# A change to a kernel

A Trainium2 kernel in raw Bass. Each change is traced through the code before it is run; then its result is given, and at the end why.

## The inputs

The reference program's inputs, by name, type and shape:

~~~text
x: float32 [12500, 256]
src: int32 [200000]
dst: int32 [200000]
L0_gnn_W_neigh: float32 [256, 256]
L0_gnn_W_self: float32 [256, 256]
L0_gnn_b_self: float32 [256]
L1_gnn_W0: float32 [256, 256]
L1_gnn_al0: float32 [4, 64]
L1_gnn_ar0: float32 [4, 64]
L1_gnn_b0: float32 [256]
L1_gnn_W1: float32 [256, 256]
L1_gnn_al1: float32 [4, 64]
L1_gnn_ar1: float32 [4, 64]
L1_gnn_b1: float32 [256]
~~~

## The kernel

This version passes the check below. Parts that the changes do not touch are left out, as marked.

~~~python
from contextlib import ExitStack
import concourse.bass as bass
from concourse import mybir
F32 = mybir.dt.float32
I32 = mybir.dt.int32
ACT = mybir.ActivationFunctionType
ALU = mybir.AluOpType
AX = mybir.AxisListType
P = 128
NODES, D, EDGES = 12500, 256, 200000
HEADS, HD = 4, 64
NT = -(-NODES // P)
NPAD = NT * P
LAST_ROWS = NODES - (NT - 1) * P
# ... lines 15 to 22 stand in the diff
ROWS = HEADS * CT
WIN = 2 * P
AW = HEADS * (HD + 1)
ROW = AW + 2 * HEADS
ACC_TILES = NT + 2
GROUP, HALF = 14, 7
NG = NT // GROUP
SB = 3
SLOPE = 0.2
LN_EPS = 1e-5
# ... lines 33 to 39 stand in the diff
    with ctx:
        def sb(name, shape, dt=F32):
            return ctx.enter_context(nc.sbuf_tensor(name, shape, dt))
        def pb(name, shape):
            return ctx.enter_context(nc.psum_tensor(name, shape, F32))
        def sem(name):
            return ctx.enter_context(nc.semaphore(name))
# ... lines 47 to 54 left out
                def _(sp):
                    for handle in shared.values():
                        sp.sem_clear(handle)
# ... lines 58 to 70 left out
        slots = sb("slots", [P, SLOTS, CT, ROW])
        onehot = sb("onehot", [P, SB, QT, WIN])
        src_t = sb("src_t", [P, NCH * CT], I32)
        negrel = sb("negrel", [P, NCH * CT])
        idx = sb("idx", [P, SLOTS, CT], I32)
# ... lines 76 to 81 left out
        before = sb("before", [P, P])
# ... lines 83 to 93 left out
        bias = [sb(f"bias{i}", [P, D]) for i in range(3)]
# ... lines 95 to 97 left out
        el_cols = sb("el_cols", [P, ROWS])
# ... lines 99 to 109 left out
        rescale = sb("rescale", [P, HEADS])
# ... lines 111 to 113 left out
        rstd = sb("rstd", [P, NT])
# ... lines 115 to 120 stand in the diff
        flat = slots[:, :, :, :].rearrange("p a b c -> p (a b c)")
        H = HALF * D
        in_a = flat[:, 0:2 * H].rearrange("p (s t d) -> p s t d", s=2, t=HALF)
# ... lines 124 to 126 left out
        lhs = hot[:, 0:1024].rearrange("p (s c) -> p s c", s=2)
        tmp_a = hot[:, 1024:1536].rearrange("p (s c) -> p s c", s=2)
        tmp_b = hot[:, 1536:2048].rearrange("p (s c) -> p s c", s=2)
        accf = acc[:, :]
        def acc_cols(tile, lo, n):
            return accf[:, bass.ds(tile * AW + lo, n)]
        pair = [pb(f"pair{i}", [P, 2, 512]) for i in range(2)]
        ps_x = pb("ps_x", [P, 512])
        ps_w = pb("ps_w", [P, 512])
        ps_c = pb("ps_c", [P, 512])
        ps_d = pb("ps_d", [P, 512])
# ... lines 138 to 163 left out
            def _(dve):
                nc.vector.memset(attn[0][:, :, :], 0.0).then_inc(s_wzero, 1)
                nc.vector.memset(attn[1][:, :, :], 0.0).then_inc(s_wzero, 1)
# ... lines 167 to 234 left out
        def edge_buf(n, dt=F32):
            v = accf[0:NCH, cols[0]:cols[0] + n]
            cols[0] += n
            return v if dt is F32 else v.bitcast(dt)
        d_i = edge_buf(CE + 2, I32)
# ... lines 240 to 246 left out
        b_first = edge_buf(QUADS, I32)
        b_last = edge_buf(QUADS, I32)
# ... lines 249 to 271 stand in the diff
                sp.dma_start(d_i[whole:whole + 1, 0:rest + 1],
                             dst[whole * CE - 1:EDGES].unsqueeze(0)).then_inc(s_eload, 16)
# ... lines 274 to 280 stand in the diff
                V = nc.vector
                step = [0]
                def then(ins):
                    step[0] += 1
                    ins.then_inc(s_ev, 1)
# ... lines 286 to 292 stand in the diff
                V.tensor_scalar(pen_f, start_f, NEG, None, ALU.mult)
                V.tensor_scalar(same_f, start_f[:, 0:CE], -1.0, 1.0, ALU.mult, ALU.add)
# ... lines 295 to 387 left out
        with nc.Block() as block:
            @block.gpsimd
            def _(pool):
                pool.memset(in_a[:, :, :, :], 0.0).then_inc(s_xz, 1)
# ... lines 392 to 394 left out
                def load(g, half, last=False):
                    half_load(sp, x, in_a, g, half, s_x[half], last)
# ... lines 397 to 438 left out
            def _(act):
                def half_relu(g, half, wait_store):
# ... lines 441 to 447 left out
                    for j in range(HALF):
                        nc.scalar.activation(in_b[:, half, j, :], in_a[:, half, j, :], ACT.Relu,
                                             bias=nbias[:, t0 + j:t0 + j + 1],
# ... lines 451 to 457 left out
        def aggregate(name, table, gat):
# ... lines 459 to 467 left out
            s["rows"] = [sem(f"{name}_rows{i}") for i in range(SLOTS)]
            if gat:
                sm("tables", SLOTS)
                for n in ("el_cols", "el_rows", "fwd_local", "bwd_local", "tile_last", "tile_first", "tile_ends",
                          "carry_old", "carry_fwd", "carry_bwd", "carry_rows", "in_left", "in_right",
                          "fwd", "bwd", "seg_max", "e", "e_max", "leaky", "old_e", "old_leaky", "old_arg",
                          "arg", "weights", "w_cols", "r_row", "rm1", "r_cols", "rescale", "rescaled",
                          "scaled"):
                    sm(n)
            with nc.Block() as block:
                @block.vector
                def _(dve):
                    nc.vector.memset(accf, 0.0)
                    if not gat:
                        nc.vector.memset(slots[:, :, :, D:D + 1], 1.0)
# ... lines 483 to 497 stand in the diff
                            if not peeled:
                                sp.wait_ge(s["sums"], QUADS * (n0 + n) - QUADS * SLOTS + 1)
                            sp.dma_start(idx[:, k, :], src_t[:, bass.ds(n * CT, CT)]).then_inc(s["idx"][k], 16)
                            if gat:
# ... lines 502 to 505 left out
                                sp.dma_start(er[:, k, :], er_rows[bass.ds(n, 1), :, :]
                                             .rearrange("c h (t p) -> (c h t) p", p=P)).then_inc(s["tables"][k], 16)
                                sp.dma_start(chain_pen[:, k, :], chain_tab[bass.ds(n, 1), :]
                                             .broadcast_to([HEADS, 2 * CT])).then_inc(s["tables"][k], 16)
                        for k in range(SLOTS):
                            load(0, k, True)
# ... lines 512 to 524 stand in the diff
                                    pool.wait_ge(s["sums"], QUADS * (n0 + n) - QUADS * SLOTS + q + 1)
                                    pool.sem_inc(pool_turn, 1)
                                for t in range(q * QT, q * QT + QT):
# ... lines 528 to 530 left out
                                    ).then_inc(s["rows"][k], 16)
                        for k in range(SLOTS):
                            gather(0, k, True)
# ... lines 534 to 539 stand in the diff
                        def one_hot(g, k, q, free):
# ... lines 541 to 544 left out
                            for t in range(QT):
                                col = n * CT + q * QT + t
                                nc.scalar.activation(onehot[:, b, t, :], lanes[:, :], ACT.Abs,
                                                     bias=negrel[:, bass.ds(col, 1)]).then_inc(s["wz0"], 1)
# ... lines 549 to 559 stand in the diff
                            nc.scalar.activation(wrow[:, :], wexp[:, :], ACT.Exp).then_inc(s["weights"], 1)
                        def chunk(g, k, nth=None, more=True):
# ... lines 562 to 569 stand in the diff
                                if gat:
                                    weigh(n0 + n + 1)
                                one_hot(g1, k1, 1, free(5))
                                one_hot(g1, k1, 2, free(6))
# ... lines 574 to 593 stand in the diff
                            pe.wait_ge(s["onehot"], qn + 1)
                            if gat:
                                pe.wait_ge(s["scaled"], qn + 1)
                            else:
                                pe.wait_ge(s["rows"][k], 16 * CT * g + 16 * CT)
# ... lines 599 to 604 stand in the diff
                                                    slots[:, k, q * QT + t, 0:cols_in],
                                                    start=(t == 0), stop=(t == QT - 1))
                            last.then_inc(s["sums"], 1)
                        def el_rows(n):
                            pe.wait_ge(s["el_cols"], n + 1)
                            pe.sem_inc(pe_turn, 1)
                            T.transpose(ps_x[0:ROWS, 0:P], el_cols[:, :], ident[:, :]).then_inc(s["el_rows"], 1)
                        def tile_ends(n):
                            pe.wait_ge(s["tile_last"], n + 1)
                            pe.wait_ge(s["tile_first"], n + 1)
                            pe.sem_inc(pe_turn, 1)
                            T.matmul(ps_c[0:HEADS, 0:2 * CT], head_mask[:, :],
                                     ends[:, :, :].rearrange("p a t -> p (a t)"),
                                     start=True, stop=True).then_inc(s["tile_ends"], 1)
# ... lines 619 to 624 left out
                        def w_cols(n):
                            pe.wait_ge(s["weights"], n + 1)
                            pe.sem_inc(pe_turn, 1)
                            T.transpose(ps_w[:, 0:ROWS], wrow[:, 0:P], ident[0:ROWS, 0:ROWS]).then_inc(s["w_cols"], 1)
                            T.matmul(ps_c[0:1, 128:128 + HEADS], wrow[:, P:P + 1], first_rows[:, :],
                                     start=True, stop=True).then_inc(s["r_row"], 1)
                        def r_cols(k, n):
                            pe.wait_ge(s["rm1"], n + 1)
                            pe.wait_ge(s["onehot"], QUADS * n + 1)
                            T.matmul(ps_d[:, 0:HEADS], onehot[0:1, (QUADS * k) % SB, 0, 0:P], rm1[:, :],
                                     start=True, stop=True).then_inc(s["r_cols"], 1)
                        def chunk(g, k, nth=None, more=True):
# ... lines 637 to 654 stand in the diff
                            el_rows(n0)
                            tile_ends(n0)
                            carry_rows(n0)
                            w_cols(n0)
# ... lines 659 to 673 stand in the diff
                            base = dve.value_load(base_row[0:1, bass.ds(QUADS * (SLOTS * g + k) + q, 1)],
                                                  min_val=0, max_val=NT)
                            dve.wait_ge(s["sums"], qn + 1)
# ... lines 677 to 680 left out
                            to = accf[:, bass.ds(base * AW, 2 * AW)].rearrange("p (w c) -> p w c", w=2)[:, :, 0:cols_in]
                            V.tensor_tensor(to, to, pair[q % 2][:, :, 0:cols_in], ALU.add).then_inc(s["added"], 1)
                        def scans(k, left, right, out_f, out_b, done_f, done_b):
                            V.tensor_tensor_scan(out_f[:, :], pen[:, k, 0:P], ps_x[0:ROWS, 0:P], left,
# ... lines 685 to 693 stand in the diff
                                            ALU.mult).then_inc(s["tile_last"], 1)
                            dve.wait_ge(s["bwd_local"], n + 1)
                            V.tensor_scalar(ends[:, 1, :], tile_mask[:, :], scan_b[:, 0:1], None,
                                            ALU.mult).then_inc(s["tile_first"], 1)
                        def carries(k, n, peeled=False):
                            dve.wait_ge(s["tile_ends"], n + 1)
# ... lines 700 to 742 left out
                        def r_minus_1(n):
                            dve.wait_ge(s["r_row"], n + 1)
                            V.tensor_scalar(rm1[:, :], ps_c[0:1, 128:128 + HEADS], 1.0, None,
                                            ALU.subtract).then_inc(s["rm1"], 1)
                        def rescale_acc(g, k, n, peeled=False):
# ... lines 748 to 750 left out
                            V.tensor_scalar(rescale[:, :], ps_d[:, 0:HEADS], 1.0, None, ALU.add).then_inc(s["rescale"], 1)
# ... lines 752 to 755 left out
                            V.tensor_tensor(v, v, rescale[:, :].unsqueeze(2).broadcast_to([P, HEADS, HD + 1]),
                                            ALU.mult).then_inc(s["rescaled"], 1)
                        def chunk(g, k, more=True, first=False):
                            n = n0 + SLOTS * g + k
# ... lines 760 to 765 stand in the diff
                                carries(k1, n + 1)
                            add(g, k, 1, first)
                            if more:
                                exponents(k1, n + 1)
# ... lines 770 to 783 stand in the diff
                            for q in range(QUADS):
                                scale(0, q, n0)
                            r_minus_1(n0)
# ... lines 787 to 797 stand in the diff
                        V = nc.vector
# ... lines 799 to 802 left out
                        dve.wait_ge(b0_, 3 * rnd + 1)
                        V.tensor_scalar(row_f, row_f, 2.0, float(NT), ALU.add, ALU.min).then_inc(b0_, 1)
                        dve.wait_ge(b0_, 3 * rnd + 2)
                        V.tensor_copy(base_row[:, :], row_f).then_inc(b0_, 1)
# ... lines 807 to 813 stand in the diff
                @block.gpsimd
                def _(pool):
                    pool.iota(lane_i, [[1, WIN]], base=0, channel_multiplier=0).then_inc(s_back, 1)
                    pool.wait_ge(s_back, 1)
                    pool.tensor_copy(lanes[:, :], lane_i)
                @block.sync
                def _(sp):
                    sp.dma_start(base_row[:, :], base_tab.rearrange("c q -> (c q)").unsqueeze(0)).then_inc(s_back_d, 16)
                    sp.wait_ge(s_back_d, 16 * back_count[0])
# ... lines 823 to 831 left out
        with nc.Block() as block:
# ... lines 833 to 853 left out
            def _(pe):
                pe.wait_ge(s_deg, 1)
                nc.tensor.matmul(ps_x[:, 0:NT], before[:, :], deg[:, :], start=True, stop=True).then_inc(s_cum, 1)
                nc.tensor.matmul(ps_w[:, 0:NT], ones[:, :], deg[:, :], start=True, stop=True).then_inc(s_cum, 1)
        s_in = [sem(f"s_in{i}") for i in range(2)]
        s_mean = sem("s_mean")
# ... lines 860 to 866 stand in the diff
        s_mv = sem("s_mv")
# ... lines 868 to 870 left out
        with nc.Block() as block:
            @block.sync
            def _(sp):
                def load(g, half, last=False, peeled=False):
                    if not peeled:
                        sp.wait_ge(s_x1o[half], 16 * g)
                    half_load(sp, x, in_a, g, half, s_in[half], last)
                    half_load(sp, h0_tab, in_b, g, half, s_in[half], False)
# ... lines 879 to 897 left out
            def _(dve):
                V = nc.vector
                def mean(g, j, first):
# ... lines 901 to 914 stand in the diff
                    dve.wait_ge(s_st, g * GROUP + GROUP)
# ... lines 916 to 919 left out
                    V.tensor_copy(mv[:, bass.ds(g * GROUP, GROUP), :], mvg[:, :, :]).then_inc(s_mv, 1)
                mean(0, 0, True)
                mean(0, 1, True)
# ... lines 923 to 932 stand in the diff
                with dve.Fori(1, NG - 1) as g:
# ... lines 934 to 936 left out
            def _(pe):
                T = nc.tensor
                def transposes(g, j, first, last):
# ... lines 940 to 945 left out
                    to = pair[j % 2][:, 0, :]
# ... lines 947 to 952 left out
                def products(g, j, first):
# ... lines 954 to 960 stand in the diff
                                        (wnT if c < 2 else wsT)[:, c % 2, :], start=(c == 0), stop=(c == 3))
                    last.then_inc(s_mm, 1)
                def group(g, first, last=False):
                    for j in range(GROUP):
                        nxt = (g, j + 1) if j + 1 < GROUP else (g + 1, 0)
                        if not (last and j == GROUP - 1):
                            transposes(*nxt, first and j + 1 < GROUP, last)
                        products(g, j, first)
                transposes(0, 0, True, False)
                group(0, True)
# ... lines 971 to 976 stand in the diff
                    for j in range(GROUP):
# ... lines 978 to 988 left out
            def _(act):
                nc.scalar.activation(rstd[:, :], mv[:, :, 1], ACT.Sqrt, bias=eps_c[:, 0:1]).then_inc(s_sq, 1)
            @block.vector
            def _(dve):
                dve.wait_ge(s_sq, 1)
                nc.vector.reciprocal(rstd[:, :], rstd[:, :]).then_inc(s_sq, 1)
                dve.wait_ge(s_sq, 2)
                nc.vector.scalar_tensor_tensor(out=nbias[:, :], in0=mv[:, :, 0], scalar=-1.0, in1=rstd[:, :],
                                               op0=ALU.mult, op1=ALU.mult)
                nc.vector.memset(z_out, 1.0)
        def gat_output(dve, act, s, b, g, j, first, to):
            pass
        def node_stage(name, norm, layer, final):
# ... lines 1002 to 1005 left out
            s_load = [stage_sem(f"node_load{i}") for i in range(2)]
# ... lines 1007 to 1012 stand in the diff
                    def load(g, half):
                        half_load(sp, x1_tab if norm else hin_tab, in_a, g, half, s_load[half], False)
                        if final:
                            half_load(sp, x1_tab, in_b, g, half, s_load[half], False)
# ... lines 1017 to 1046 left out
                def _(act):
# ... lines 1048 to 1060 left out
                    def z_copy(g, j, first):
# ... lines 1062 to 1066 left out
                        to = z_out[:, j // HALF, j % HALF, 0:AW].rearrange("p (h d) -> p h d", h=HEADS)[:, :, 0:HD]
                        nc.scalar.activation(to, zp[:, 0:D].rearrange("p (h d) -> p h d", h=HEADS),
                                             ACT.Copy).then_inc(s["z"], 1)
                    def group(g, first, last=False):
                        for j in range(GROUP):
                            if not (last and j >= GROUP - ahead):
# ... lines 1073 to 1082 stand in the diff
                    group(NG - 1, False, last=True)
                @block.vector
                def _(dve):
                    V = nc.vector
# ... lines 1087 to 1107 stand in the diff
                        dve.wait_ge(s["exp"], t + 1)
                        if not final and not first and j % HALF == 0:
                            dve.wait_ge(s_hout[j // HALF], 16 * g)
                        to = acc_cols(t, 0, D) if final else in_b[:, j // HALF, j % HALF, :]
                        e = V.scalar_tensor_tensor(out=tmp_a[:, j % 2, :] if final else to, in0=tmp_b[:, j % 2, :],
                                                   scalar=-1.0, in1=tmp_a[:, j % 2, :], op0=ALU.add, op1=ALU.max)
                        if final:
                            e.then_inc(s["elu"], 1)
                            dve.wait_ge(s["elu"], t + 1)
                            V.tensor_tensor(to, tmp_a[:, j % 2, :], in_b[:, j // HALF, j % HALF, :],
# ... lines 1118 to 1129 stand in the diff
                        dve.wait_ge(s["z"], t + 1)
                        if not first:
# ... lines 1132 to 1135 left out
                        V.tensor_copy(z_out[:, j // HALF, j % HALF, AW:ROW], zp[:, D:D + 2 * HEADS]).then_inc(s["zel"], 1)
                        V.tensor_copy(er_stage[:, j, :], zp[:, D + HEADS:D + 2 * HEADS]).then_inc(s["zer"], 1)
# ... lines 1138 to 1158 stand in the diff
                        T = nc.tensor
                        def transposes(g, j, first):
                            t = g * GROUP + j
                            pe.wait_ge(s["h"], t + 1)
                            if not (first and j < 2):
                                pe.wait_ge(s["cp"], t - 1)
                            for c in range(2):
                                last = T.transpose(pair[j % 2][:, 0, c * P:c * P + P],
                                                   in_b[:, j // HALF, j % HALF, c * P:c * P + P], ident[:, :])
                            last.then_inc(s["tr"], 1)
                        def products(g, j, first):
# ... lines 1170 to 1176 left out
                                                start=(c == 0), stop=(c == 1))
# ... lines 1178 to 1188 stand in the diff
                            pool.wait_ge(s["pos"], g + 1)
                            pool.wait_ge(s["zer"], g * GROUP + GROUP)
                            pool.sem_inc(pool_turn, 1)
                            for j in range(GROUP):
                                pool.indirect_dma_start(
# ... lines 1194 to 1201 stand in the diff
        same = accf[0:NCH, CE * HEADS:CE * HEADS + CE]
# ... lines 1203 to 1210 left out
                def _(sp):
                    sp.dma_start(val, er_start.rearrange("(c e) h -> c (e h)", e=CE)).then_inc(s_l, 16)
                    sp.dma_start(same, same_tab).then_inc(s_l, 16)
                    for h in range(HEADS):
                        sp.wait_ge(s_f, h + 1)
                        sp.dma_start(er_rows[:, h, :], filled[:, h, :]).then_inc(s_o, 16)
                    sp.wait_ge(s_o, 16 * HEADS)
                @block.gpsimd
                def _(pool):
                    pool.indirect_dma_start(er_init[:, :], None, z_tab,
                                            bass.IndirectOffsetOnAxis(ap=first_dst[:, 0:1], axis=0)).then_inc(s_g, 16)
                @block.vector
                def _(dve):
                    dve.wait_ge(s_l, 32)
                    dve.wait_ge(s_g, 16)
                    for h in range(HEADS):
                        nc.vector.tensor_tensor_scan(filled[:, h, :], same, val[:, h:CE * HEADS:HEADS],
                                                     er_init[:, AW + HEADS + h:AW + HEADS + h + 1],
                                                     ALU.mult, ALU.add).then_inc(s_f, 1)
# ... lines 1230 to 1236 left out
            def _(dve):
                nc.vector.memset(z_out, 1.0).then_inc(s_ones, 1)
# ... lines 1239 to 1260 left out
~~~

## The check

Each version is built for the chip and then run in the instruction-level simulator with its race detector on. The run must end, and the outputs must be finite and agree with the reference within bounds. A version can fail by a data race, a semaphore race, a deadlock, NaN or inf, wrong values, a read of memory that it has not written, or a refusal by the build. The simulator fills memory that was never written with NaN and refuses most reads of bytes that still belong to an earlier tile.

## Change 1, to the kernel above

~~~diff
--- before.py
+++ after.py
@@ -15,8 +15,10 @@
 CT = 16
 CE = CT * P
 SLOTS = 3
-NCH = -(-EDGES // (CE * SLOTS)) * SLOTS
+NCH = -(-EDGES // CE)
 ITER = NCH // SLOTS
+TAIL = NCH % SLOTS
+USES = [ITER + (k < TAIL) for k in range(SLOTS)]
 EPAD = NCH * CE
 QUADS, QT = 4, 4
 QE = QT * P
@@ -33,7 +35,7 @@
 NEG = -1e30
 PAD_NODE = NPAD - 1
 NOWHERE = EPAD
-assert NT == NG * GROUP and NCH <= P and PAD_NODE >= NODES
+assert TAIL and NT == NG * GROUP and NCH == EDGES // CE + 1 <= P and EDGES % QE and PAD_NODE >= NODES
 def gnn_kernel(nc, x, src, dst, w_neigh, w_self, b_self,
                w0, al0, ar0, b0, w1, al1, ar1, b1, out):
     ctx = ExitStack()
@@ -115,6 +117,7 @@
         nbias = sb("nbias", [P, NT])
         deg_inv = sb("deg_inv", [P, NT])
         deg = sb("deg", [P, NT])
+        w_inv = sb("w_inv", [P, NT * HEADS])
         er_stage = sb("er_stage", [P, GROUP, HEADS])
         pos_stage = sb("pos_stage", [P, GROUP], I32)
         er_init = sb("er_init", [NCH, ROW])
@@ -249,23 +252,25 @@
         span_i = edge_buf(QUADS, I32)
         span_f = edge_buf(QUADS)
         span_m = edge_buf(1)
+        d_last = edge_buf(QUADS, I32)
         whole, rest = EDGES // CE, EDGES % CE
         s_pad = sem("s_pad")
         s_eload = sem("s_eload")
         s_ev = sem("s_ev")
         s_estore = sem("s_estore")
-        zero_view = accf[:, 16384:16384 + CE * HEADS * NCH // P]
+        zero_view = accf[:, 16384:16384 + EPAD * HEADS // P]
         with nc.Block() as block:
             @block.vector
             def _(dve):
                 nc.vector.memset(d_i, PAD_NODE).then_inc(s_pad, 1)
+                nc.vector.memset(d_last, PAD_NODE).then_inc(s_pad, 1)
                 nc.vector.memset(s_i, 0).then_inc(s_pad, 1)
                 nc.vector.memset(zero_view, 0.0).then_inc(s_pad, 1)
                 dve.wait_ge(s_pad, 1)
                 nc.vector.memset(d_i[0:1, 0:1], -1).then_inc(s_pad, 1)
             @block.sync
             def _(sp):
-                sp.wait_ge(s_pad, 4)
+                sp.wait_ge(s_pad, 5)
                 rows = bass.AP(tensor=dst.tensor, offset=CE - 1, ap=[[CE, whole - 1], [1, CE + 2]])
                 sp.dma_start(d_i[1:whole, :], rows).then_inc(s_eload, 16)
                 sp.dma_start(d_i[0:1, 1:CE + 2], dst[0:CE + 1].unsqueeze(0)).then_inc(s_eload, 16)
@@ -274,7 +279,15 @@
                 sp.dma_start(s_i[0:whole, :], src[0:whole * CE].rearrange("(c e) -> c e", e=CE)).then_inc(s_eload, 16)
                 sp.dma_start(s_i[whole:whole + 1, 0:rest], src[whole * CE:EDGES].unsqueeze(0)).then_inc(s_eload, 16)
                 sp.dma_start(er_start.rearrange("(p e) h -> p (e h)", p=P), zero_view).then_inc(s_eload, 16)
-                sp.wait_ge(s_eload, 96)
+                with nc.allow_non_contiguous_dma(reason="an edge per quad, once"):
+                    sp.dma_start(d_last[0:whole, :], bass.AP(tensor=dst.tensor, offset=QE - 1,
+                                                             ap=[[CE, whole], [QE, QUADS]])).then_inc(s_eload, 16)
+                    sp.dma_start(d_last[whole:whole + 1, 0:rest // QE],
+                                 bass.AP(tensor=dst.tensor, offset=whole * CE + QE - 1,
+                                         ap=[[CE, 1], [QE, rest // QE]])).then_inc(s_eload, 16)
+                sp.dma_start(d_last[whole:whole + 1, rest // QE:rest // QE + 1],
+                             dst[EDGES - 1:EDGES].unsqueeze(0)).then_inc(s_eload, 16)
+                sp.wait_ge(s_eload, 144)
         with nc.Block() as block:
             @block.vector
             def _(dve):
@@ -286,7 +299,7 @@
                     dve.wait_ge(s_ev, step[0])
                 V.tensor_copy(s_f, s_i)
                 V.tensor_single_scalar(b_first, d_i[:, 1:1 + CE:QE], 7, op=ALU.logical_shift_right)
-                V.tensor_single_scalar(b_last, d_i[:, QE:CE + 1:QE], 7, op=ALU.logical_shift_right)
+                V.tensor_single_scalar(b_last, d_last, 7, op=ALU.logical_shift_right)
                 V.tensor_copy(first_dst[:, :], d_i[:, 1:2])
                 then(V.tensor_copy(d_f, d_i))
                 then(V.tensor_tensor(start_f, d_f[:, 0:CE + 1], d_f[:, 1:CE + 2], ALU.not_equal))
@@ -483,15 +496,10 @@
                 @block.gpsimd
                 def _(pool):
                     pool.memset(carry[:, :], NEG)
-            def body(fn, first, steady, last):
-                for k in range(SLOTS):
-                    first(k)
-                return fn
             with nc.Fori(0, rounds) as rnd:
                 with nc.Block() as block:
                     @block.sync
                     def _(sp):
-                        turn0 = sp.snap(rnd * ITER)
                         n0 = sp.snap(rnd * NCH)
                         def load(g, k, peeled):
                             n = SLOTS * g + k
@@ -512,13 +520,15 @@
                         with sp.Fori(1, ITER) as g:
                             for k in range(SLOTS):
                                 load(g, k, False)
+                        for k in range(TAIL):
+                            load(ITER, k, False)
                     @block.gpsimd
                     def _(pool):
-                        turn0 = pool.snap(rnd * ITER)
+                        turn0 = [pool.snap(rnd * u) for u in USES]
                         n0 = pool.snap(rnd * NCH)
                         def gather(g, k, peeled):
                             n = SLOTS * g + k
-                            pool.wait_ge(s["idx"][k], 16 * (turn0 + g) + 16)
+                            pool.wait_ge(s["idx"][k], 16 * (turn0[k] + g) + 16)
                             pool.sem_inc(pool_turn, 1)
                             for q in range(QUADS):
                                 if not peeled:
@@ -534,6 +544,8 @@
                         with pool.Fori(1, ITER) as g:
                             for k in range(SLOTS):
                                 gather(g, k, False)
+                        for k in range(TAIL):
+                            gather(ITER, k, False)
                     @block.scalar
                     def _(act):
                         n0 = act.snap(rnd * NCH)
@@ -549,11 +561,6 @@
                             act.wait_ge(s["wz0"], CT * (n0 + n) + q * QT + QT)
                             nc.scalar.activation(onehot[:, b, :, :], onehot[:, b, :, :], ACT.Relu,
                                                  bias=one_c[:, 0:1], scale=-1.0).then_inc(s["onehot"], 1)
-                        def pack_el(g, k, n):
-                            act.wait_ge(s["rows"][k], 16 * CT * g + 16 * CT)
-                            nc.scalar.activation(el_cols[:, :].rearrange("p (h t) -> p h t", h=HEADS),
-                                                 slots[:, k, :, AW:AW + HEADS].rearrange("p t h -> p h t"),
-                                                 ACT.Copy).then_inc(s["el_cols"], 1)
                         def weigh(n):
                             act.wait_ge(s["arg"], n + 1)
                             act.wait_ge(s["old_arg"], n + 1)
@@ -562,8 +569,6 @@
                             n = SLOTS * g + k
                             g1, k1 = (g, k + 1) if k + 1 < SLOTS else (g + 1, 0)
                             free = (lambda i: None) if nth is None else (lambda i: nth * QUADS + i)
-                            if more and gat:
-                                pack_el(g1, k1, n0 + n + 1)
                             one_hot(g, k, 3, free(3))
                             if more:
                                 one_hot(g1, k1, 0, free(4))
@@ -574,20 +579,19 @@
                         for q in range(3):
                             one_hot(0, 0, q, q)
                         if gat:
-                            pack_el(0, 0, n0)
                             weigh(n0)
                         for k in range(SLOTS):
                             chunk(0, k, nth=k)
-                        with act.Fori(1, ITER - 1) as g:
+                        with act.Fori(1, ITER) as g:
                             for k in range(SLOTS):
                                 chunk(g, k)
-                        for k in range(SLOTS):
-                            chunk(ITER - 1, k, more=(k + 1 < SLOTS))
+                        for k in range(TAIL):
+                            chunk(ITER, k, more=(k + 1 < TAIL))
                     @block.tensor
                     def _(pe):
                         T = nc.tensor
                         n0 = pe.snap(rnd * NCH)
-                        def quad(g, k, q, nth):
+                        def quad(g, k, q, nth, between=None):
                             n = SLOTS * g + k
                             qn = QUADS * (n0 + n) + q
                             b = (QUADS * k + q) % SB
@@ -599,6 +603,8 @@
                             if nth is None or nth * QUADS + q >= 2:
                                 pe.wait_ge(s["added"], qn - 1)
                             for w in range(2):
+                                if w and between:
+                                    between()
                                 for t in range(QT):
                                     last = T.matmul(pair[q % 2][:, w, 0:cols_in],
                                                     onehot[:, b, t, w * P:w * P + P],
@@ -637,18 +643,12 @@
                             n = n0 + SLOTS * g + k
                             g1, k1 = (g, k + 1) if k + 1 < SLOTS else (g + 1, 0)
                             more = more and gat
-                            if more:
-                                el_rows(n + 1)
-                            quad(g, k, 0, nth)
-                            if more:
-                                tile_ends(n + 1)
-                            quad(g, k, 1, nth)
+                            quad(g, k, 0, nth, (lambda: el_rows(n + 1)) if more else None)
+                            quad(g, k, 1, nth, (lambda: tile_ends(n + 1)) if more else None)
                             if more:
                                 carry_rows(n + 1)
                             quad(g, k, 2, nth)
-                            if more:
-                                w_cols(n + 1)
-                            quad(g, k, 3, nth)
+                            quad(g, k, 3, nth, (lambda: w_cols(n + 1)) if more else None)
                             if more:
                                 r_cols(k1, n + 1)
                         if gat:
@@ -659,15 +659,15 @@
                             r_cols(0, n0)
                         for k in range(SLOTS):
                             chunk(0, k, nth=k)
-                        with pe.Fori(1, ITER - 1) as g:
+                        with pe.Fori(1, ITER) as g:
                             for k in range(SLOTS):
                                 chunk(g, k)
-                        for k in range(SLOTS):
-                            chunk(ITER - 1, k, more=(k + 1 < SLOTS))
+                        for k in range(TAIL):
+                            chunk(ITER, k, more=(k + 1 < TAIL))
                     @block.vector
                     def _(dve):
                         V = nc.vector
-                        turn0 = dve.snap(rnd * ITER)
+                        turn0 = [dve.snap(rnd * u) for u in USES]
                         n0 = dve.snap(rnd * NCH)
                         def add(g, k, q, first):
                             qn = QUADS * (n0 + SLOTS * g + k) + q
@@ -685,9 +685,14 @@
                                                  ALU.add, ALU.max).then_inc(s[done_f], 1)
                             V.tensor_tensor_scan(out_b[:, P - 1::-1], pen[:, k, P:0:-1], ps_x[0:ROWS, P - 1::-1], right,
                                                  ALU.add, ALU.max).then_inc(s[done_b], 1)
+                        def pack_el(g, k, n):
+                            dve.wait_ge(s["rows"][k], 16 * CT * g + 16 * CT)
+                            V.tensor_copy(el_cols[:, :].rearrange("p (h t) -> p h t", h=HEADS),
+                                          slots[:, k, :, AW:AW + HEADS].rearrange("p t h -> p h t")
+                                          ).then_inc(s["el_cols"], 1)
                         def local_maxima(g, k, n):
                             dve.wait_ge(s["el_rows"], n + 1)
-                            dve.wait_ge(s["tables"][k], 48 * (turn0 + g) + 48)
+                            dve.wait_ge(s["tables"][k], 48 * (turn0[k] + g) + 48)
                             scans(k, NEG, NEG, scan_f, scan_b, "fwd_local", "bwd_local")
                             dve.wait_ge(s["fwd_local"], n + 1)
                             V.tensor_scalar(ends[:, 0, :], tile_mask[:, :], scan_f[:, P - 1:P], None,
@@ -760,6 +765,7 @@
                             g1, k1 = (g, k + 1) if k + 1 < SLOTS else (g + 1, 0)
                             more = more and gat
                             if more:
+                                pack_el(g1, k1, n + 1)
                                 local_maxima(g1, k1, n + 1)
                             add(g, k, 0, first)
                             if more:
@@ -770,14 +776,15 @@
                             add(g, k, 2, first)
                             if more:
                                 scale(k1, 0, n + 1)
+                                r_minus_1(n + 1)
                                 scale(k1, 1, n + 1)
-                                r_minus_1(n + 1)
+                            add(g, k, 3, first)
+                            if more:
                                 scale(k1, 2, n + 1)
                                 scale(k1, 3, n + 1)
-                            add(g, k, 3, first)
-                            if more:
                                 rescale_acc(g1, k1, n + 1)
                         if gat:
+                            pack_el(0, 0, n0)
                             local_maxima(0, 0, n0)
                             carries(0, n0, peeled=True)
                             exponents(0, n0)
@@ -787,11 +794,11 @@
                             rescale_acc(0, 0, n0, peeled=True)
                         for k in range(SLOTS):
                             chunk(0, k, first=True)
-                        with dve.Fori(1, ITER - 1) as g:
+                        with dve.Fori(1, ITER) as g:
                             for k in range(SLOTS):
                                 chunk(g, k)
-                        for k in range(SLOTS):
-                            chunk(ITER - 1, k, more=(k + 1 < SLOTS))
+                        for k in range(TAIL):
+                            chunk(ITER, k, more=(k + 1 < TAIL))
                 with nc.Block() as block:
                     @block.vector
                     def _(dve):
@@ -807,7 +814,7 @@
                     @block.gpsimd
                     def _(pool):
                         pool.memset(carry[:, :], NEG)
-                        pool.inc_swdge_sem(s["rows"], [16 * CT * ITER] * SLOTS, mode="sub")
+                        pool.inc_swdge_sem(s["rows"], [16 * CT * u for u in USES], mode="sub")
             clear_stage_sems()
             s_back = sem(f"{name}_back")
             with nc.Block() as block:
@@ -860,7 +867,7 @@
         s_tr = sem("s_tr")
         s_cp = sem("s_cp")
         s_mm = sem("s_mm")
-        s_xb = sem("s_xb")
+        s_biased = sem("s_biased")
         s_x1 = sem("s_x1")
         s_st = sem("s_st")
         s_ag = sem("s_ag")
@@ -901,14 +908,11 @@
                     if not (first and j < 2):
                         dve.wait_ge(s_tr, g * GROUP + j - 1)
                     V.tensor_scalar(tmp_b[:, j % 2, :], acc_cols(g * GROUP + j, 0, D), deg_inv[:, bass.ds(g * GROUP + j, 1)], None, ALU.mult).then_inc(s_mean, 1)
-                def finish(g, j, first):
+                def finish(g, j):
                     t = g * GROUP + j
                     v = in_a[:, j // HALF, j % HALF, :]
                     dve.wait_ge(s_mm, t + 1)
-                    V.tensor_tensor(tmp_a[:, j % 2, :], ps_w[:, 0:D] if j % 2 else ps_d[:, 0:D],
-                                    v, ALU.add).then_inc(s_xb, 1)
-                    dve.wait_ge(s_xb, t + 1)
-                    V.tensor_tensor(v, tmp_a[:, j % 2, :], bias[0][:, :], ALU.add).then_inc(s_x1, 1)
+                    V.tensor_tensor(v, v, ps_w[:, 0:D] if j % 2 else ps_d[:, 0:D], ALU.add).then_inc(s_x1, 1)
                     dve.wait_ge(s_x1, t + 1)
                     V.bn_stats(stats[:, j, :], v).then_inc(s_st, 1)
                 def aggregate_stats(g):
@@ -923,10 +927,10 @@
                 def group(g, first, last=False):
                     for j in range(GROUP):
                         if j == 0 or j == HALF:
-                            dve.wait_ge(s_in[j // HALF], 32 * g + 32 + (16 if last and j else 0))
-                        finish(g, j, first)
+                            dve.wait_ge(s_biased, 2 * g + j // HALF + 1)
                         if not (last and j >= GROUP - 2):
                             mean(*((g, j + 2) if j + 2 < GROUP else (g + 1, j + 2 - GROUP)), False)
+                        finish(g, j)
                     aggregate_stats(g)
                     dve.wait_ge(s_mv, g + 1)
                 group(0, True)
@@ -954,7 +958,7 @@
                     t = g * GROUP + j
                     pe.wait_ge(s_cp, t + 1)
                     if not (first and j < 2):
-                        pe.wait_ge(s_xb, t - 1)
+                        pe.wait_ge(s_x1, t - 1)
                     to = ps_w if j % 2 else ps_d
                     for c in range(4):
                         last = T.matmul(to[:, 0:D], lhs[:, j % 2, c * P:c * P + P],
@@ -971,6 +975,18 @@
                 with pe.Fori(1, NG - 1) as g:
                     group(g, False)
                 group(NG - 1, False, last=True)
+            @block.gpsimd
+            def _(pool):
+                def add_bias(g, half, count):
+                    pool.wait_ge(s_in[half], count)
+                    v = in_a[:, half, :, :]
+                    pool.tensor_tensor(v, v, bias[0][:, :].unsqueeze(1).broadcast_to([P, HALF, D]),
+                                       ALU.add).then_inc(s_biased, 1)
+                with pool.Fori(0, NG - 1) as g:
+                    for half in range(2):
+                        add_bias(g, half, 32 * g + 32)
+                add_bias(NG - 1, 0, 32 * NG)
+                add_bias(NG - 1, 1, 32 * NG + 16)
             @block.scalar
             def _(act):
                 def copies(g, first):
@@ -1007,6 +1023,26 @@
             s_hout = [stage_sem(f"node_hout{i}") for i in range(2)]
             s_zout = [stage_sem(f"node_zout{i}") for i in range(2)]
             z_w = None if final else wz[layer]
+            ahead = 3
+            def next_tile(g, j, n=1):
+                return (g, j + n) if j + n < GROUP else (g + 1, j + n - GROUP)
+            def lhs_copy(eng, g, j, first):
+                t = g * GROUP + j
+                eng.wait_ge(s["tr"], t + 1)
+                if not (first and j < 2):
+                    eng.wait_ge(s["mm"], t - 1)
+                to, of = lhs[:, j % 2, 0:D], pair[j % 2][:, 0, 0:D]
+                (nc.vector.tensor_copy(to, of) if norm else
+                 nc.scalar.activation(to, of, ACT.Copy)).then_inc(s["cp"], 1)
+            if not norm:
+                with nc.Block() as block:
+                    @block.vector
+                    def _(dve):
+                        sums = accf.rearrange("p (t h d) -> p t h d", h=HEADS, d=HD + 1)[:, 0:NT, :, HD]
+                        inv = w_inv[:, :].rearrange("p (t h) -> p t h", h=HEADS)
+                        nc.vector.tensor_scalar(inv, sums, 1e-30, None, ALU.max).then_inc(s["den"], 1)
+                        dve.wait_ge(s["den"], 1)
+                        nc.vector.reciprocal(w_inv[:, :], w_inv[:, :])
             with nc.Block() as block:
                 @block.sync
                 def _(sp):
@@ -1073,10 +1109,13 @@
                                 tile(*((g, j + ahead) if j + ahead < GROUP else (g + 1, j + ahead - GROUP)),
                                      first and j + ahead < GROUP)
                             if not final:
+                                if not norm and not (last and j == GROUP - 1):
+                                    lhs_copy(act, *next_tile(g, j), first and j + 1 < GROUP)
                                 z_copy(g, j, first)
-                    ahead = 2 if norm else 1
                     for j in range(ahead):
                         tile(0, j, True)
+                    if not norm and not final:
+                        lhs_copy(act, 0, 0, True)
                     group(0, True)
                     with act.Fori(1, NG - 1) as g:
                         group(g, False)
@@ -1087,21 +1126,18 @@
                     def activated(g, j, first):
                         t = g * GROUP + j
                         v = acc_cols(t, 0, AW).rearrange("p (h d) -> p h d", h=HEADS)
+                        a = tmp_a[:, j % 2, :]
+                        if not (first and j < 2):
+                            dve.wait_ge(s["h"], t - 1)
+                        V.tensor_tensor(a.rearrange("p (h d) -> p h d", h=HEADS), v[:, :, 0:HD],
+                                        w_inv[:, bass.ds(t * HEADS, HEADS)].unsqueeze(2)
+                                        .broadcast_to([P, HEADS, HD]),
+                                        ALU.mult).then_inc(s["div"], 1)
                         if j == 0 or j == HALF:
-                            dve.wait_ge(s_load[j // HALF], (32 if final else 16) * (g + 1))
-                        V.tensor_scalar(rescale[:, :], v[:, :, HD], 1e-30, None, ALU.max).then_inc(s["den"], 1)
-                        dve.wait_ge(s["den"], t + 1)
-                        V.reciprocal(rescale[:, :], rescale[:, :]).then_inc(s["rec"], 1)
-                        dve.wait_ge(s["rec"], t + 1)
-                        a = tmp_a[:, j % 2, :]
-                        V.tensor_tensor(a.rearrange("p (h d) -> p h d", h=HEADS), v[:, :, 0:HD],
-                                        rescale[:, :].unsqueeze(2).broadcast_to([P, HEADS, HD]),
-                                        ALU.mult).then_inc(s["div"], 1)
+                            dve.wait_ge(s["bias"], 2 * g + j // HALF + 1)
                         dve.wait_ge(s["div"], t + 1)
                         V.tensor_tensor(a, a, in_a[:, j // HALF, j % HALF, :], ALU.add).then_inc(s["res"], 1)
                         dve.wait_ge(s["res"], t + 1)
-                        V.tensor_tensor(a, a, bias[layer if not final else 2][:, :], ALU.add).then_inc(s["bias"], 1)
-                        dve.wait_ge(s["bias"], t + 1)
                         V.tensor_scalar(tmp_b[:, j % 2, :], a, 0.0, None, ALU.min).then_inc(s["neg"], 1)
                     def elu(g, j, first):
                         t = g * GROUP + j
@@ -1118,12 +1154,6 @@
                                             ALU.add).then_inc(s["h"], 1)
                         else:
                             e.then_inc(s["h"], 1)
-                    def lhs_copy(g, j, first):
-                        t = g * GROUP + j
-                        dve.wait_ge(s["tr"], t + 1)
-                        if not (first and j < 2):
-                            dve.wait_ge(s["mm"], t - 1)
-                        V.tensor_copy(lhs[:, j % 2, 0:D], pair[j % 2][:, 0, 0:D]).then_inc(s["cp"], 1)
                     def tails(g, j, first):
                         t = g * GROUP + j
                         dve.wait_ge(s["mm"], t + 1)
@@ -1138,21 +1168,38 @@
                     def group(g, first, last=False):
                         for j in range(GROUP):
                             if not norm:
-                                if not (last and j >= GROUP - 1):
-                                    activated(*((g, j + 1) if j + 1 < GROUP else (g + 1, 0)),
-                                              first and j + 1 < GROUP)
-                                elu(g, j, first)
+                                if not (last and j >= GROUP - ahead):
+                                    activated(*next_tile(g, j, ahead), first and j + ahead < GROUP)
+                                if not (last and j >= GROUP - ahead + 1):
+                                    elu(*next_tile(g, j, ahead - 1), first and j + ahead - 1 < GROUP)
                             if not final:
-                                lhs_copy(g, j, first)
+                                if norm and not (last and j == GROUP - 1):
+                                    lhs_copy(dve, *next_tile(g, j), first and j + 1 < GROUP)
                                 tails(g, j, first)
                         if not final:
                             V.tensor_copy(pos_stage[:, :], seg_pos[:, bass.ds(g * GROUP, GROUP)]).then_inc(s["pos"], 1)
-                    if not norm:
-                        activated(0, 0, True)
+                    if norm:
+                        lhs_copy(dve, 0, 0, True)
+                    else:
+                        for j in range(ahead):
+                            activated(0, j, True)
+                            if j:
+                                elu(0, j - 1, True)
                     group(0, True)
                     with dve.Fori(1, NG - 1) as g:
                         group(g, False)
                     group(NG - 1, False, last=True)
+                def add_bias(pool, g, half):
+                    pool.wait_ge(s_load[half], (32 if final else 16) * (g + 1))
+                    v = in_a[:, half, :, :]
+                    pool.tensor_tensor(v, v, bias[2 if final else layer][:, :].unsqueeze(1)
+                                       .broadcast_to([P, HALF, D]), ALU.add).then_inc(s["bias"], 1)
+                if final:
+                    @block.gpsimd
+                    def _(pool):
+                        with pool.Fori(0, NG) as g:
+                            for half in range(2):
+                                add_bias(pool, g, half)
                 if not final:
                     @block.tensor
                     def _(pe):
@@ -1178,11 +1225,14 @@
                             last.then_inc(s["mm"], 1)
                         def group(g, first, last=False):
                             for j in range(GROUP):
-                                transposes(g, j, first)
+                                if not (last and j == GROUP - 1):
+                                    transposes(*next_tile(g, j), first and j + 1 < GROUP)
                                 products(g, j, first)
+                        transposes(0, 0, True)
                         group(0, True)
-                        with pe.Fori(1, NG) as g:
+                        with pe.Fori(1, NG - 1) as g:
                             group(g, False)
+                        group(NG - 1, False, last=True)
                     @block.gpsimd
                     def _(pool):
                         def scatter(g):
@@ -1194,8 +1244,16 @@
                                     er_start, bass.IndirectOffsetOnAxis(ap=pos_stage[:, j:j + 1], axis=0),
                                     er_stage[:, j, :], None, bounds_check=EPAD - 1,
                                     oob_is_err=False).then_inc(s["scat"], 16)
-                        with pool.Fori(0, NG) as g:
+                        if not norm:
+                            add_bias(pool, 0, 0)
+                            add_bias(pool, 0, 1)
+                        with pool.Fori(0, NG - 1) as g:
+                            if not norm:
+                                add_bias(pool, g + 1, 0)
                             scatter(g)
+                            if not norm:
+                                add_bias(pool, g + 1, 1)
+                        scatter(NG - 1)
                         pool.wait_ge(s["scat"], 16 * NT)
             clear_stage_sems()
         val = accf[0:NCH, 0:CE * HEADS]
~~~

### Trace

**1. Hunks in order.**
- Constants: NCH, ITER, new TAIL and USES, new assert.
- New SBUF `w_inv`.
- Edge stage: `d_last` cut from `accf`, one more `s_pad` increment, three more DMAs on `s_eload`, and `b_last` reads `d_last`.
- Aggregate: `turn0` becomes a list, loops gain a tail, `pack_el` moves from ScalarE to VectorE, PE helper work moves between the `w` halves of a quad, scales 2 and 3 move after add 3, and the `rows` subtraction becomes per slot.
- First node stage: GpSimd adds bias into `in_a`, `s_xb` becomes `s_biased`, `finish` works in place, `mean` comes earlier.
- `node_stage`: `ahead = 3`, `lhs_copy` is shared by two engines, a `w_inv` block is new, GpSimd adds bias, PE transposes run one tile ahead, scatter is peeled.

**2. Constants.** 200000/2048 gives NCH = 98, ITER = 32, TAIL = 2, USES = [33, 33, 32]. EPAD = 200704. `zero_view` is 6272 columns ending at 22656, below 100·260 = 26000, and `(p e) h` gives 1568·4 = 6272. The assert holds: 98 = 97+1, and 200000 % 512 = 320.

**3. `d_last`.** whole = 97, rest = 1344, rest // QE = 2. The first DMA's largest index is 511 + 96·2048 + 1536 = 198655. Row 97 receives edges 511 and 1023 of its chunk, then edge 199999 in column 2, and column 3 stays PAD_NODE from the memset. The destinations are disjoint. `s_pad` now has five increments and SP waits for 5. Nine DMAs give 144. Old `d_i` column QE is edge QE-1, since column 0 is the preceding edge, so full quads agree. In quad 2 the new last block ignores pads; a pad outside the window has an all-zero one-hot row. The other edge buffers are left out, so overlap with column 16384 cannot be summed; four columns are added.

**4. Per-slot counts.** Does slot 2's shorter use upset a wait? `idx[k]` waits `16 * (turn0[k] + g) + 16` with `turn0[k] = rnd*USES[k]`. Slot 0 at g = 32 in round 0 needs 528 = 16·33, and round 1 starts at 544. Slot 2 ends at 512 and restarts at 528. `tables` works the same with 48. `rows` drops by 256·33, 256·33 and 256·32 in a later block, so the local wait `16*CT*g + 16*CT` starts from zero again. `sums`, `added` and `onehot` use n0 = 98·rnd. Closed.

**5. Tail.** Steady loops run g = 1..31. Chunk (31, 2) prepares (32, 0). Tail chunk k=0 has more = (1<2), k=1 has more = (2<2) false. SP and Pool load (32, 0) and (32, 1). ScalarE, PE and VectorE agree on 98 chunks. One-hot slot (4k+q)%3 stays continuous, because 12 is a multiple of 3.

**6. `pack_el` on VectorE.** Who protects `el_cols`? VectorE waited `el_rows >= n+1` in `local_maxima(n)` before packing n+1, so PE's read is finished. The source is guarded by `rows[k]`. Could it block? Chunk n+1's gather needs sums of chunk n-2, which VectorE has already added. A later gather into that slot waits on `sums`, reached on PE only after `el_rows` waited `el_cols`. Closed.

**7. PE middle work.** Chunk n, quad 0: `scaled` 4n+1 is met in the previous chunk; `added >= 4n-1` likewise. The w=0 matmuls run, then `el_rows(n+1)` waits a pack that VectorE issues first. VectorE does its local scans and then waits on sums of quad 0, which no later VectorE work gates. Quad 1: `tile_ends` needs those scans. Quad 3: `added >= 4n+2` is met by add 1; `w_cols(n+1)` waits weights, produced by ScalarE after `exponents`, itself after add 1. VectorE's scale 0, before add 3, waits for `w_cols`, which precedes w=1. `r_minus_1` then feeds `r_cols` after quad 3. No cycle.

Banks: `pair[q%2]` spans two banks, one per w; the helpers write ps_x, ps_w and ps_c. By the Trainium skill's PSUM page a `first_mm` clears only its own bank, so neither group suffers. Is ps_w still being read when `w_cols(n+2)` writes? Quad 3 of chunk n+1 first waits for all four of that chunk's scales. ps_c: `tile_ends(n+2)` waits on VectorE results issued after `r_minus_1(n+1)`, and engine order plus semaphores cover that read.

**8. First node stage.** `s_biased` runs 1..14; `finish` waits 2g + half + 1. Pool waits 32g+32, and 32·7+16 for the last half, the same numbers VectorE used. `products` waits `s_x1 >= t-1`, meaning finish(t-2) has read its bank. `V.tensor_tensor(v, v, ps…)` has one PSUM input, legal. Pool's operands are SBUF. `mean(t+2)` waits `s_tr >= t+1`; PE's transposes(t) need no VectorE work later than mean(t), so hoisting it does not stall. Reloads of `in_a` follow the store of x1, which follows `finish`.

**9. `w_inv`.** [P, 98·4]; the block writes max then reciprocal with a `den` wait of 1, and the block ends before readers start. Columns 64 of each head exist in the 260-wide tile. The final stage overwrites `acc` columns only afterwards. It adds 1568 bytes per partition; the full SBUF total cannot be formed from the printed lines.

**10. VectorE pipeline, not norm.** Prelude: act0, act1, elu0, act2 (h≥1), elu1. Iteration t: activated(t+3) waits h ≥ t+2, i.e. elu(t+1), from the previous iteration; elu(t+2) waits exp(t+2), issued by ScalarE in iteration t-1. Last group: activated stops after j=10 (tile 13), elu after j=11 (tile 13). Parity slots of tmp_a/tmp_b are freed by `h`.

**11. ScalarE and PE.** ScalarE iteration t: tile(t+3), `lhs_copy(t+1)` (tr ≥ t+2, mm ≥ t), z_copy(t). PE: transposes(t+1) need h(t+1) and cp ≥ t, then products(t). cp(t) came in the preceding iteration or the prelude. No wait points forward. The norm variant runs the copy on VectorE before tails(t), with the same counts. Transposes use alternate pair banks from the copy in flight.

**12. Pool in node stage.** activated(g+1, 0) falls in iteration 11 of group g and needs bias 2g+3, issued before `scatter(g)`. activated(g+1, 7), in iteration 4 of the next group, needs add_bias(g+1, 1), after scatter(g), whose `pos` is already given. Could scatter(g) hold back the first of these? It is queued behind it, so no. Final: `in_b` is covered through Pool's wait of 32(g+1). The SP lines that wait before reloading are left out; they matter if they count the redefined `bias` semaphore, and this cannot be seen.

**13. Weighing.** No printed line shows a fault. The riskiest new access is VectorE's read of `in_a` after Pool rewrote it, closed by `dve.wait_ge(s["bias"], 2 * g + j // HALF + 1)`. The remaining risk lies in the unprinted SP waits and space. The forecast is a pass.

Verdict before the run: it passes the check (chance of passing: 79 in 100).

### Result

The version passed the check.

## Why change 1 passed

A near version failed with a data race:

~~~text
RaceCondition: Single-core race (core 0)
WRITE(onehot) without proper synchronization with prior op READ(onehot) which is DVE instruction #4660, but this WRITE is only synchronized with DVE instructions through #4658.
Prior Instruction I-10368 : DVE TensorScalarPtr wait:S[node_exp]>=1 out=[dt.float32@slots_set+3584:[[12864, 128], [1, 256]]] in=[dt.float32@onehot_set+1536:[[3072, 128], [1, 256]], -1, dt.float32@onehot_set+1024:[[3072, 128], [1, 256]]] op0=AluOpType.add reverse0=False op1=AluOpType.max reverse1=False apply_transpose=False is_tensor_scalar_addr=False is_scalar_tensor_tensor=True is_tensor_tensor_scan=False negate_second_output=False  update:S[node_h]++1
[cut]
~~~

From that version to this one:

~~~diff
--- before.py
+++ after.py
@@ -1128,4 +1128,6 @@
                         v = acc_cols(t, 0, AW).rearrange("p (h d) -> p h d", h=HEADS)
                         a = tmp_a[:, j % 2, :]
+                        if not (first and j < 2):
+                            dve.wait_ge(s["h"], t - 1)
                         V.tensor_tensor(a.rearrange("p (h d) -> p h d", h=HEADS), v[:, :, 0:HD],
                                         w_inv[:, bass.ds(t * HEADS, HEADS)].unsqueeze(2)
@@ -1235,7 +1237,4 @@
                     def _(pool):
                         def scatter(g):
-                            if not norm:
-                                for half in range(2):
-                                    add_bias(pool, g, half)
                             pool.wait_ge(s["pos"], g + 1)
                             pool.wait_ge(s["zer"], g * GROUP + GROUP)
@@ -1246,6 +1245,14 @@
                                     er_stage[:, j, :], None, bounds_check=EPAD - 1,
                                     oob_is_err=False).then_inc(s["scat"], 16)
-                        with pool.Fori(0, NG) as g:
+                        if not norm:
+                            add_bias(pool, 0, 0)
+                            add_bias(pool, 0, 1)
+                        with pool.Fori(0, NG - 1) as g:
+                            if not norm:
+                                add_bias(pool, g + 1, 0)
                             scatter(g)
+                            if not norm:
+                                add_bias(pool, g + 1, 1)
+                        scatter(NG - 1)
                         pool.wait_ge(s["scat"], 16 * NT)
             clear_stage_sems()
~~~

The change most easily breaks where `activated` runs three tiles ahead and reuses `tmp_a[:, j % 2, :]`. `elu(t-2)` reads that half as `in1=tmp_a[:, j % 2, :]`, and also reads the same half of `tmp_b`. `activated(t)` then overwrites `tmp_a` with its multiply. Both run on VectorE, but the skill's DRAIN section says the flush does not make a same-engine read-after-write safe. Here the hazard is a write after a read, and the message shows the checker wants a semaphore for that too.

The line that keeps it right is `dve.wait_ge(s["h"], t - 1)`: `elu(t-2)` is the increment that brings `h` to t-1 in the non-final stage, and in the final stage the later add does so.

The near version lacks that wait. Its message names `READ(onehot)` by a DVE `TensorScalarPtr` with `op1=AluOpType.max`, waiting `S[node_exp]>=1` and updating `node_h`: this is `elu` of tile 0. Its inputs lie 512 elements apart and are 256 columns wide, fitting `tmp_a` and `tmp_b`. The writer is cut off; it is likely the multiply of `activated(0, 2)`.

The near version also ran both `add_bias` calls inside `scatter(g)`. The message does not speak of that; its effect alone was not run.

On a chip. No chip run of this version is shown, and a pass in the simulator leaves that open.

The trace in hindsight. The forecast was right. Step 10 decided it: it says the parity slots "are freed by `h`", which is the guard the near version lacked, though it does not quote the line; step 13 ranks the `in_a` read as riskiest instead.

Step 10 recounts: "activated(t+3) waits h ≥ t+2, i.e. elu(t+1)" is correct. Step 12 holds: `activated(g+1, 0)` comes at j = 11, before `pos` of group g, so its bias must precede `scatter(g)`.

The result settles step 12's doubt about SP's reload waits and step 13's about space, both resting on left-out lines, for build and simulator only. Step 3's edge-buffer sum rests on left-out lines too.

To carry over. When a pipeline is deepened over two-slot scratch tiles, find the last reader of each slot and check that a wait or an explicit drain puts the new, earlier write behind that read, even when both run on VectorE.
